# A change to a kernel

A Trainium2 kernel in raw Bass. Each change is traced through the code before it is run; then its result is given, and at the end why.

## The inputs

From the reference program:

~~~python
kernel_name = 'mk_gnn_ffn_d1_gnn_r8_961ee9'
~~~

The reference program's inputs, by name, type and shape:

~~~text
x: float32 [6250, 768]
src: int32 [100000]
dst: int32 [100000]
L0_gnn_W1: float32 [768, 768]
L0_gnn_b1: float32 [768]
L0_gnn_W2: float32 [768, 768]
L0_gnn_b2: float32 [768]
L0_ffn_phi: float32 [768, 32, 32]
L0_ffn_scale: float32 [1]
L0_ffn_w1: float32 [32, 768, 384]
L0_ffn_b1: float32 [32, 384]
L0_ffn_w2: float32 [32, 384, 768]
L0_ffn_b2: float32 [32, 768]
~~~

## The kernel

This version passes the check below. Parts that the changes do not touch are left out, as marked.

~~~python
from contextlib import ExitStack
import concourse.bass as bass
from concourse import mybir
F32 = mybir.dt.float32
F16 = mybir.dt.float16
I32 = mybir.dt.int32
ALU = mybir.AluOpType
ACT = mybir.ActivationFunctionType
AX_X = mybir.AxisListType.X
P = 128
N = 6250
D = 768
E = 100000
DC = D // P
NBR = (N + P - 1) // P
NB = 50
TAIL = N - (NBR - 1) * P
# ... lines 18 to 21 left out
CW = 18
NT = NBR * CT
ACCS = 4
# ... lines 25 to 67 left out
        self.eng, self.sem, self.n, self.base = eng, sem, 0, 0
# ... lines 69 to 83 left out
    cw_dram = nc.dram_tensor("cw_dram", (NBR * P, 2 * K), F16).ap()
    with ExitStack() as top:
        def sb(name, shape, dt):
            return top.enter_context(nc.sbuf_tensor(name, shape, dt))
        ident16 = sb("ident16", [P, P], F16)
        valid = sb("valid", [P, NB], F32)
        iota_x = sb("iota_x", [P, P, CW], F16)
        dloc = sb("dloc", [P, NT + CW - CT], F16)
        idx = sb("idx", [P, NT], I32)
        tab = sb("tab", [1, 4 * NBR], I32)
        dinv = sb("dinv", [P, NBR], F32)
        dinv_as = sb("dinv_as", [P, NBR], F32)
        dinv_s2 = sb("dinv_s2", [P, NBR], F32)
        dinv_g = sb("dinv_g", [P, NBR], F32)
        lnf = sb("lnf", [P, NBR], F32)
        lnb = sb("lnb", [P, NBR], F32)
        xs = sb("xs", [P, NBR * D], F32)
        slots, phi_mem, misc_mem, rows_mem, sums_mem = pieces(xs, (DC * K, DC * K, 4 * D, CT * D, G * HC * D))
        slots = slots.rearrange("p (c k) -> p c k", c=DC)
        w1_second = xs[:, DC * K:DC * K + G * DC * H].rearrange("p (g c h) -> p g c h", g=G, c=DC)
        phi_mem, rows_mem = phi_mem.bitcast(F16), rows_mem.bitcast(F16)
        sems = phase_semaphores(nc, top)
        w_in = [nc.alloc_semaphore(f"w_in{q}") for q in range(2)]
        sems.extend(w_in)
        prepare(nc, x, src, dst, src_pad, dst_pad, tab_dram, xs[:, :].rearrange("p (b d) -> p b d", b=NBR), dloc, idx, tab, dinv, dinv_as,
                lnf, lnb, valid, ident16, iota_x, table1, W1, W2, w_in)
        w1_in = [nc.alloc_semaphore(f"w1_in{q}") for q in range(2 * G)]
        w2_in = [nc.alloc_semaphore(f"w2_in{q}") for q in range(G)]
        sems.extend(w1_in + w2_in)
        w1_first = rows_mem[:, 0:2 * G * DC * H].bitcast(F32).rearrange("p (g c h) -> p g c h", g=G, c=DC)
        w2_place = sums_mem[:, :].rearrange("p (g c d) -> p g c d", g=G, c=HC)
        with ExitStack() as mid:
            phi_h = phi_mem[:, 0:DC * K].rearrange("p (c k) -> p c k", c=DC)
            phi_l = phi_mem[:, DC * K:2 * DC * K].rearrange("p (c k) -> p c k", c=DC)
            brow2 = mid.enter_context(nc.sbuf_tensor("brow2", [P, D], F32))
            scl = mid.enter_context(nc.sbuf_tensor("scl", [P, 1], F32))
            with ExitStack() as conv:
                def sbc(name, shape, dt):
                    return conv.enter_context(nc.sbuf_tensor(name, shape, dt))
                Ws = sbc("Ws", [P, 4 * DC * D], F16)
                brow1 = sbc("brow1", [P, D], F32)
                inv1 = sbc("inv1", [P, 1], F32)
                out2 = sbc("out2", [P, 1], F32)
                first_layer(nc, x, x_pad, table1, table2, w_in, b1, b2, phi, scale, Ws, brow1, brow2, inv1, out2, idx, dloc, tab, dinv, dinv_as, dinv_s2,
                            dinv_g, phi_h, phi_l, scl, slots, phi_mem, ident16, iota_x, rows_mem, sums_mem, misc_mem)
            xn_mem = mid.enter_context(nc.sbuf_tensor("xn_mem", [P, (XN - 2) * 2 * D], F16))
            dw_mem = mid.enter_context(nc.sbuf_tensor("dw_mem", [P, DW * 2 * K], F16))
            second_layer(nc, table2, idx, dloc, tab, dinv_g, brow2, valid, phi_h, phi_l, scl, slots, ident16, iota_x,
                         x_pad, x2_dram, cw_dram, rows_mem, sums_mem, misc_mem, w1, w2, w1_first, w1_second, w2_place, w1_in, w2_in,
                         xn_mem, dw_mem)
            mixture(nc, w1, eb1, w2, eb2, slots, cw_dram, part_dram, x2_dram, ident16, out, rows_mem, w1_first, w1_second, w2_place, w1_in, w2_in,
                    iota_x, idx, xn_mem, dw_mem, brow2)
def prepare(nc, x, src, dst, src_pad, dst_pad, tab_dram, acc, dloc, idx, tab, dinv, dinv_as,
            lnf, lnb, valid, ident16, iota_x, table1, W1, W2, w_in):
    with ExitStack() as ctx:
        sems = phase_semaphores(nc, ctx)
        def sem(name):
            sems.append(nc.alloc_semaphore(name))
            return sems[-1]
        def sb(name, shape, dt):
            return ctx.enter_context(nc.sbuf_tensor(name, shape, dt))
        def ps(name, shape, dt):
            return ctx.enter_context(nc.psum_tensor(name, shape, dt))
        TR = 5
        YB = 3
        DG = 3
        WB = DC * K // D
        XCH = 7
# ... lines 152 to 159 stand in the diff
        work = near[:, 0:QC, :].bitcast(F32)
        work2 = near[:, QC:2 * QC, :].bitcast(F32)
        ident32 = sb("ident32", [P, P], F32)
        ones32 = sb("ones32", [P, P], F32)
        total = sb("total", [P, NBR], F32)
        nmean = sb("nmean", [P, NBR], F32)
        squares = sb("squares", [P, NBR], F32)
        iota_j = sb("iota_j", [P, P], F16)
        arena = sb("arena", [P, TR * 2 * D], F16)
        stage = arena[:, :].rearrange("p (s d) -> p s d", s=TR)
        early = arena[:, 3 * 2 * D:5 * 2 * D]
        below = early[:, 0:P * QC].rearrange("p (n q) -> p n q", q=QC)
        rows_b = early[:, P * QC:P * QC + 2 * P].bitcast(I32)
        less_b = early[:, P * QC + 2 * P:P * QC + 3 * P]
        same, before = (m.rearrange("p (n q) -> p n q", q=QC) for m in pieces(early[:, P * QC + 3 * P:], (NB * QC, NB * QC)))
        junk = sb("junk", [P, 2, D], F16)
        less = near[:, :, :].bitcast(F32)
        dg = sb("dg", [P, DG, P], F32)
        ones16 = sb("ones16", [P, P], F16)
        full16 = sb("full16", [P, P], F16)
        next16 = sb("next16", [P, P], F16)
        nextf16 = sb("nextf16", [P, P], F16)
        last16 = sb("last16", [P, P], F16)
        lastf16 = sb("lastf16", [P, P], F16)
        last_i = sb("last_i", [P, QC], I32)
        last_l = sb("last_l", [P, QC], I32)
        lo16 = sb("lo16", [P, QC], F16)
        hi16 = sb("hi16", [P, QC], F16)
        row_i = sb("row_i", [P, NB], I32)
        row16 = sb("row16", [P, NB], F16)
        in_row16 = sb("in_row16", [P, NB], F16)
        in_row = sb("in_row", [P, XCH], F32)
        row_bi = sb("row_bi", [P, 1], I32)
        row_bf = sb("row_bf", [P, 1], F32)
        in_row_b = sb("in_row_b", [P, 1], F32)
        edge_b = sb("edge_b", [P, 1], F32)
        diag_r16 = sb("diag_r16", [P, NB], F16)
        diag_c16 = sb("diag_c16", [P, NB], F16)
        st = sb("st", [P, 3, 2, 6], F32)
        mv = sb("mv", [P, 3, 2], F32)
        diff = sb("diff", [P, P], F32)
        node = sb("node", [P, NB], F32)
        ones_b = sb("ones_b", [P, NBR], F32)
        b_id = sb("b_id", [P, NBR], F32)
        b_num = sb("b_num", [P, NBR - 1], F32)
        slot = sb("slot", [P, QC], F32)
        cum = sb("cum", [P, NBR], F32)
        lead_all = sb("lead_all", [P, NB], F32)
        lead = lead_all[:, 0:NBR]
        counts = sb("counts", [P, NBR], F32)
        int_b = sb("int_b", [P, NBR], I32)
        ft = sb("ft", [P, NBR], F32)
        tiles = sb("tiles", [P, NBR], F32)
        small = sb("small", [P, NBR], F32)
        big = sb("big", [P, NBR], F32)
        lack = sb("lack", [P, NBR], F32)
        over = sb("over", [P, NBR], F32)
        lack_s = sb("lack_s", [P, NBR], F32)
        lack_x, over_s = pieces(sb("pos_b", [P, 2 * NBR], F32), (NBR, NBR))
        pos_of = sb("pos_of", [P, 2], F32)
        found_b = sb("found_b", [P, 3], F32)
        small_s = sb("small_s", [P, NBR], F32)
        big_s = sb("big_s", [P, NBR], F32)
        n_over = sb("n_over", [P, NBR], F32)
        n_lack = sb("n_lack", [P, NBR], F32)
        bin_b = sb("bin_b", [P, NBR], F32)
        own_b = sb("own_b", [P, NBR], F32)
        gave = sb("gave", [P, NBR], F32)
        gave_s = sb("gave_s", [P, NBR], F32)
        gave_x = sb("gave_x", [P, NBR], F32)
        code_own = sb("code_own", [P, NBR], F32)
        code_don = sb("code_don", [P, NBR], F32)
        t_b = sb("t_b", [P, NBR], F32)
        at_bin = sb("at_bin", [P, QC, NBR], F32)
        at_tmp = sb("at_tmp", [P, QC, NBR], F32)
        cmp_b, diag_b, pos_tmp = at_bin[:, 0:3, :], at_tmp[:, 0:3, :], at_bin[:, 3:5, :]
        s_bin = sb("s_bin", [P, QC], F32)
        s_pos = sb("s_pos", [P, QC], F32)
        s_sum = sb("s_sum", [P, QC], F32)
        s_int = sb("s_int", [P, QC], I32)
        s_fld = sb("s_fld", [P, QC], I32)
        s_before = sb("s_before", [P, QC], F32)
        s_r = sb("s_r", [P, QC], F32)
        s_base = sb("s_base", [P, QC], F32)
        s_id = sb("s_id", [P, QC], F32)
        s_y = sb("s_y", [P, QC], F32)
        s_is = sb("s_is", [P, QC], F32)
        s_found = sb("s_found", [P, QC], F32)
        s_did = sb("s_did", [P, QC], F32)
        s_dt = sb("s_dt", [P, QC], F32)
        bk128 = sb("bk128", [P, QC], F32)
        tk_i = sb("tk_i", [P, QC], I32)
        tab_i = sb("tab_i", [P, QC, 4], I32)
        rstd = sb("rstd", [P, NBR], F32)
        psT = ps("psT", [P, 1024], F32)
        ps_y = ps("ps_y", [P, YB, 1024], F32)
        iotas = sem("iotas")
        consts = sem("consts")
        fills = sem("fills")
        dst_in = sem("dst_in")
        src_in = sem("src_in")
        dst_out = sem("dst_out")
        src_out = sem("src_out")
        x_in = [sem(f"x_in{c}") for c in range(NCH)]
        codes = sem("codes")
        rows_found = sem("rows_found")
        bounds_found = sem("bounds_found")
# ... lines 267 to 273 stand in the diff
        counted = sem("counted")
        deg_done = sem("deg_done")
        rooted = sem("rooted")
        dve = sem("prep_dve")
        placed = sem("placed")
        diag_r = sem("diag_r")
        spread_r = sem("spread_r")
        steps_ready = sem("steps_ready")
        tiles_in = sem("tiles_in")
        tiles_f = sem("tiles_f")
        tiles_t = sem("tiles_t")
        tiles_s = sem("tiles_s")
        rows_t = sem("rows_t")
        tab_ready = sem("tab_ready")
        tab_out = sem("tab_out")
        tab_in = sem("tab_in")
        totals = sem("totals")
        means = sem("means")
        sq_ready = sem("sq_ready")
        momented = sem("momented")
        var_ready = sem("var_ready")
        std_ready = sem("std_ready")
        factors = sem("factors")
        dg_ready = [sem("dg_by_vector"), sem("dg_by_scalar")]
        y_ready = sem("t1_y")
        row_hi = sem("t1_hi")
        row_lo = sem("t1_lo")
        stored = [sem(f"t1_st{t}") for t in range(TR)]
        def chunk(c):
            return slice(c * XCH, (c + 1) * XCH)
        def of_act(c):
            return range(c * XCH, c * XCH + BY_ACT[c])
        def of_dve(c):
            return range(c * XCH + BY_ACT[c], (c + 1) * XCH)
        def n_act(c):
            return sum(BY_ACT[:c])
        def by_scalar(b):
            return b % 2 == 1
        def x_whole(c):
            return 32 if c == NCH - 1 else 16
        with nc.Block() as block:
            @block.sync
            def _(sp):
                full = (QC - 1) * P * P
                rest = EF - (QC - 1) * P
                def load_edges(raw, e, landed):
                    sp.dma_start(raw[:, 0:QC - 1, :], e[0:full].rearrange("(q p e) -> p q e", p=P, e=P)).then_inc(landed, 16)
# ... lines 321 to 339 stand in the diff
                for b in range(NBR):
# ... lines 341 to 348 stand in the diff
                        sp.dma_start(acc[:, half * WB + c, :], (W1, W2)[half][c * P:(c + 1) * P, :]).then_inc(w_in[half], 16)
                    if b == 28:
                        sp.wait_ge(tab_ready, 1)
                        sp.dma_start(tab_dram.rearrange("(q p) c -> p q c", p=P), tab_i[:, :, :]).then_inc(tab_out, 16)
                    if b == 28 + 4:
                        sp.wait_ge(tab_out, 16)
                        of_bins = tab_dram[0:NT, :].rearrange("(o b t) c -> o b t c", o=1, t=CT)
                        row = tab[:, :].rearrange("o (b c) -> o b c", c=4)
                        sp.dma_start(row[:, :, 0:2], of_bins[:, :, 0, 0:2], allow_slow_non_contiguous=True).then_inc(tab_in, 16)
                        sp.dma_start(row[:, :, 2:3], of_bins[:, :, CT - 1, 2:3], allow_slow_non_contiguous=True).then_inc(tab_in, 16)
                sp.wait_ge(tab_in, 32)
                for t in range(TR):
                    sp.wait_ge(stored[t], 16 * len(range(t, NBR, TR)))
            @block.gpsimd
            def _(pool):
                pool.iota(iota_j[:, :], [[1, P]], base=0, channel_multiplier=0, allow_small_or_imprecise_dtypes=True).then_inc(iotas, 1)
                pool.iota(diff[:, :], [[1, P]], base=0, channel_multiplier=-1, allow_small_or_imprecise_dtypes=True).then_inc(iotas, 1)
                pool.iota(node[:, :], [[P, NB]], base=0, channel_multiplier=1, allow_small_or_imprecise_dtypes=True).then_inc(iotas, 1)
                pool.iota(slot[:, :], [[P, QC]], base=0, channel_multiplier=1, allow_small_or_imprecise_dtypes=True).then_inc(iotas, 1)
                pool.iota(b_num[:, :], [[CT, NBR - 1]], base=CT, channel_multiplier=0, allow_small_or_imprecise_dtypes=True).then_inc(iotas, 1)
                pool.iota(b_id[:, :], [[1, NBR]], base=0, channel_multiplier=0, allow_small_or_imprecise_dtypes=True).then_inc(iotas, 1)
                pool.wait_ge(dst_out, 16)
                pool.wait_ge(bounds_ready, 1)
                pool.indirect_dma_start(out=rows_b[0:NB, :], out_offset=None, in_=dst_pad,
                                        in_offset=bass.IndirectOffsetOnAxis(ap=row_bi[0:NB, 0:1], axis=0)).then_inc(bounds_in, 16)
                pool.wait_ge(rows_ready, 1)
                def near_rows(c):
                    wait(pool, counted, c - 1)
                    for b in range(c * XCH, (c + 1) * XCH):
                        pool.indirect_dma_start(out=near[:, b % NEAR, :], out_offset=None, in_=dst_pad,
                                                in_offset=bass.IndirectOffsetOnAxis(ap=row_i[:, b:b + 1], axis=0)).then_inc(near_in[c % 2], 16)
                def tiles(first, end):
                    for q in range(first, end):
                        for raw, pad in ((raw_src, src_pad), (raw_dst, dst_pad)):
# ... lines 383 to 389 stand in the diff
                pool.wait_ge(src_out, 16)
                tiles(0, 2)
                near_rows(4)
                tiles(2, 4)
                near_rows(5)
                tiles(4, 6)
                near_rows(6)
                tiles(6, QC)
            @block.scalar
            def _(act):
                def x_sum(c, n):
                    k, b = n_act(c) + n, c * XCH + n
                    if n == 0:
                        act.wait_ge(x_in[c], x_whole(c))
                        wait(act, sq_ready, k)
                    wait(act, totals, k - 1)
                    nc.scalar.activation(junk[:, k % 2, :], acc[:, b, :], ACT.Copy, accum_out=total[:, b:b + 1]).then_inc(totals, 1)
                def x_mean(c):
                    at = c * XCH
                    act.wait_ge(totals, n_act(c + 1))
                    nc.scalar.activation(nmean[:, at:at + BY_ACT[c]], total[:, at:at + BY_ACT[c]], ACT.Copy, scale=-1.0 / D).then_inc(means, 1)
                def x_square(c, n):
                    k, b = n_act(c) + n, c * XCH + n
                    if n == 0:
                        act.wait_ge(means, c + 1)
                    wait(act, sq_ready, k - 1)
                    nc.scalar.activation(junk[:, k % 2, :], acc[:, b, :], ACT.Square, bias=nmean[:, b:b + 1],
                                         accum_out=squares[:, b:b + 1]).then_inc(sq_ready, 1)
                def roots(c):
                    act.wait_ge(deg_done, c + 1)
                    nc.scalar.activation(dinv[:, chunk(c)], psT[:, 512 + c * XCH:512 + (c + 1) * XCH], ACT.Sqrt).then_inc(rooted, 1)
                    act.wait_ge(var_ready, c + 1)
                    nc.scalar.activation(rstd[:, chunk(c)], rstd[:, chunk(c)], ACT.Sqrt).then_inc(std_ready, 1)
                def high_half(b):
                    act.wait_ge(y_ready, b + 1)
                    wait(act, stored[b % TR], 16 * (b // TR))
                    nc.scalar.activation(stage[:, b % TR, 0:D], ps_y[:, b % YB, 0:D], ACT.Identity, bias=lnb[:, b:b + 1]).then_inc(row_hi, 1)
                def factor(b):
                    if b < NBR and by_scalar(b):
# ... lines 429 to 437 stand in the diff
                    for n in range(BY_ACT[c]):
# ... lines 439 to 444 stand in the diff
                    later = c + 2 < NCH
                    for n in range(XCH):
                        factor(c * XCH + n + 2)
                        high_half(c * XCH + n)
# ... lines 449 to 460 stand in the diff
                    pe.wait_ge(counted, c + 1)
                    wait(pe, rooted, c)
                    at = psT[:, 512 + c * XCH:512 + (c + 1) * XCH]
                    nc.tensor.matmul(at, ident16[:, :], ones16[:, 0:XCH], start=True, stop=False)
                    nc.tensor.matmul(at, nextf16[:, :], row16[:, chunk(c)], start=False, stop=False)
                    nc.tensor.matmul(at, next16[:, :], in_row16[:, chunk(c)], start=False, stop=False)
                    nc.tensor.matmul(at, lastf16[0:NB, :], diag_r16[0:NB, c * XCH + 1:(c + 1) * XCH + 1], start=False, stop=False)
                    nc.tensor.matmul(at, last16[0:NB, :], diag_c16[0:NB, c * XCH + 1:(c + 1) * XCH + 1], start=False, stop=True).then_inc(deg_done, 1)
                def normalised(first, end):
                    for b in range(first, end):
                        pe.wait_ge(dg_ready[b % 2], b // 2 + 1)
                        wait(pe, row_lo, b - YB + 1)
                        for at, e in ((0, 512), (512, D)):
                            mm = nc.tensor.matmul(ps_y[:, b % YB, at:e], dg[:, b % DG, :], acc[:, b, at:e], start=True, stop=True)
                        mm.then_inc(y_ready, 1)
                def turn_tiles(of, done):
                    for q in range(QC):
                        mm = nc.tensor.transpose(psT[:, q * P:(q + 1) * P], of[:, q, :], ident32[:, :])
                    mm.then_inc(done, 1)
                pe.wait_ge(codes, 3)
                for q in range(QC):
                    mm = nc.tensor.matmul(psT[0:NB, 512:512 + NB], before[:, :, q], ones16[:, 0:NB], start=(q == 0), stop=(q == QC - 1))
                mm.then_inc(bounds_found, 1)
                for q in range(QC):
                    nc.tensor.matmul(psT[:, 0:NB], ones16[:, :], before[:, :, q], start=(q == 0), stop=False)
                for q in range(QC):
                    mm = nc.tensor.matmul(psT[:, 0:NB], below[:, :, q], same[:, :, q], start=False, stop=(q == QC - 1))
                mm.then_inc(rows_found, 1)
                pe.wait_ge(bounds_diag, 2)
                pe.wait_ge(rows_ready, 2)
                nc.tensor.matmul(psT[:, 0:NB], full16[0:NB, :], diag_r16[0:NB, :], start=True, stop=False)
                nc.tensor.matmul(psT[:, 0:NB], ones16[0:NB, :], diag_c16[0:NB, :], start=False, stop=True).then_inc(lead_r, 1)
                def spread():
                    pe.wait_ge(diag_r, 3)
                    nc.tensor.matmul(psT[:, 0:3 * NBR], ones32[:, :], diag_b.rearrange("p q b -> p (q b)"), start=True, stop=True).then_inc(spread_r, 1)
                spread()
                degrees(0)
                for c in range(NCH - 1):
                    normalised(c * XCH, c * XCH + 2)
                    degrees(c + 1)
                    normalised(c * XCH + 2, (c + 1) * XCH)
                last = (NCH - 1) * XCH
                pe.wait_ge(tiles_f, 2)
                pe.wait_ge(rooted, NCH)
                turn_tiles(work2, tiles_t)
                normalised(last, last + 3)
                pe.wait_ge(tiles_s, 1)
                turn_tiles(work, rows_t)
                normalised(last + 3, NBR)
            @block.vector
            def _(v):
                link = Chain(v, dve)
                v.memset(raw_dst[:, QC - 1, :], BEHIND).then_inc(fills, 1)
                v.memset(raw_src[:, QC - 1, :], 0).then_inc(fills, 1)
                v.memset(acc[:, NBR - 1:NBR, :], 0.0).then_inc(fills, 1)
                v.memset(ones16[:, :], 1.0)
                v.memset(full16[:, :], float(P))
                v.memset(ones32[:, :], 1.0)
                v.memset(ones_b[:, :], 1.0)
                v.memset(dloc[:, NT:NT + CW - CT], -1.0)
                v.memset(tab_i[:, :, 3:4], 0)
                v.wait_ge(iotas, 6)
                link(v.tensor_copy(iota_x[:, :, :], iota_j[:, :].unsqueeze(2).to_broadcast([P, P, CW])))
                v.tensor_scalar(ident16[:, :], diff[:, :], 0.0, None, ALU.is_equal)
                v.tensor_scalar(ident32[:, :], diff[:, :], 0.0, None, ALU.is_equal)
                link(v.tensor_scalar(last16[:, :], iota_j[:, :], float(P - 1), None, ALU.is_equal))
                v.tensor_scalar(lastf16[:, :], last16[:, :], float(P), None, ALU.mult)
# ... lines 528 to 530 left out
                v.tensor_scalar(valid[:, :], node[:, :], float(N), None, ALU.is_lt)
                def moments(c, n):
                    b = of_dve(c)[n]
                    v.wait_ge(x_in[c], x_whole(c))
                    for q in range(2):
                        last = v.bn_stats(st[:, n, q, :], acc[:, b, q * (D // 2):(q + 1) * (D // 2)])
                    link(last)
                    v.bn_aggr(mv[:, n, :], st[:, n, :, :].rearrange("p q s -> p (q s)")).then_inc(momented, 1)
# ... lines 539 to 555 left out
                moments(0, 0)
                moments(0, 1)
# ... lines 558 to 584 left out
                def match_bins():
# ... lines 586 to 597 left out
                    for q in range(3):
                        v.tensor_scalar(diag_b[:, q, :], ident32[:, 0:NBR], found_b[:, q:q + 1], None, ALU.mult).then_inc(diag_r, 1)
# ... lines 600 to 676 left out
                    link(v.tensor_scalar(s_sum[:, :], s_sum[:, :], float(SPARE_ACC), None, ALU.add))
                    v.tensor_copy(tab_i[:, :, 2], s_sum[:, :]).then_inc(tab_ready, 1)
                def donor_rows():
                    link(v.scalar_tensor_tensor(s_did[:, :], s_found[:, :], -float(NOWHERE), s_did[:, :], ALU.mult, ALU.add))
                    link(v.tensor_scalar(s_did[:, :], s_did[:, :], float(NOWHERE), None, ALU.add))
                    link(v.tensor_tensor(s_dt[:, :], s_dt[:, :], s_y[:, :], ALU.add))
                    link(v.tensor_tensor(s_is[:, :], s_pos[:, :], s_r[:, :], ALU.is_lt))
                    link(v.tensor_tensor(s_base[:, :], s_base[:, :], s_pos[:, :], ALU.add))
                    link(v.tensor_tensor(s_base[:, :], s_base[:, :], s_dt[:, :], ALU.subtract))
                    link(v.tensor_tensor(s_base[:, :], s_base[:, :], s_is[:, :], ALU.mult))
                    link(v.tensor_tensor(s_dt[:, :], s_dt[:, :], s_base[:, :], ALU.add))
                    link(v.tensor_scalar(s_dt[:, :], s_dt[:, :], float(ET - 1), 0.0, ALU.min, ALU.max))
                    v.tensor_copy(tk_i[:, :], s_dt[:, :]).then_inc(steps_ready, 1)
                    link(v.tensor_tensor(s_id[:, :], s_id[:, :], s_did[:, :], ALU.subtract))
                    link(v.tensor_tensor(s_id[:, :], s_id[:, :], s_is[:, :], ALU.mult))
                    link(v.tensor_tensor(s_id[:, :], s_id[:, :], s_did[:, :], ALU.add))
                    link(v.tensor_scalar(bk128[:, :], s_id[:, :], float(P), None, ALU.mult))
                def count(c):
                    v.wait_ge(near_in[c % 2], 16 * XCH * (c // 2 + 1))
                    half = slice(c % 2 * XCH, (c % 2 + 1) * XCH)
                    link(v.tensor_tensor(less[:, half, :], near[:, half, :],
                                         node[:, chunk(c)].unsqueeze(2).to_broadcast([P, XCH, P]), ALU.is_lt))
                    link(v.tensor_reduce(in_row[:, :], less[:, half, :], AX_X, ALU.add))
                    v.tensor_copy(in_row16[:, chunk(c)], in_row[:, :]).then_inc(counted, 1)
                def variances(c):
                    if of_dve(c):
                        at, n = of_dve(c)[0], len(of_dve(c))
                        v.wait_ge(momented, of_dve(c).stop - n_act(c + 1))
                        v.tensor_scalar(nmean[:, at:at + n], mv[:, 0:n, 0], -1.0, None, ALU.mult)
                        link(v.tensor_scalar(rstd[:, at:at + n], mv[:, 0:n, 1], EPS_LN, None, ALU.add))
                    at = of_act(c)[0]
                    v.wait_ge(sq_ready, n_act(c + 1))
                    v.tensor_scalar(rstd[:, at:at + BY_ACT[c]], squares[:, at:at + BY_ACT[c]], 1.0 / D, EPS_LN, ALU.mult, ALU.add).then_inc(var_ready, 1)
                def scales(c):
                    v.wait_ge(rooted, c + 1)
                    link(v.reciprocal(dinv[:, chunk(c)], dinv[:, chunk(c)]))
                    v.tensor_scalar(dinv_as[:, chunk(c)], dinv[:, chunk(c)], AS, None, ALU.mult)
                    v.wait_ge(std_ready, c + 1)
                    link(v.reciprocal(rstd[:, chunk(c)], rstd[:, chunk(c)]))
                    link(v.scalar_tensor_tensor(lnf[:, chunk(c)], rstd[:, chunk(c)], XS, dinv[:, chunk(c)], ALU.mult, ALU.mult))
                    v.wait_ge(means, c + 1)
                    v.tensor_tensor(lnb[:, chunk(c)], nmean[:, chunk(c)], lnf[:, chunk(c)], ALU.mult).then_inc(factors, 1)
                def factor(b):
                    if b < NBR and not by_scalar(b):
                        wait(v, y_ready, b - DG + 1)
                        v.tensor_scalar(dg[:, b % DG, :], ident32[:, :], lnf[:, b:b + 1], None, ALU.mult).then_inc(dg_ready[0], 1)
                def low_half(b):
                    v.wait_ge(row_hi, b + 1)
                    v.scalar_tensor_tensor(stage[:, b % TR, D:2 * D], ps_y[:, b % YB, 0:D], lnb[:, b:b + 1], stage[:, b % TR, 0:D],
                                           ALU.add, ALU.subtract).then_inc(row_lo, 1)
                def tile_places():
                    v.wait_ge(tiles_in, 16 * 2 * QC)
                    for q in range(QC):
                        last = v.tensor_scalar(work2[:, q, :], raw_dst[:, q, :], bk128[:, q:q + 1], None, ALU.subtract)
                    last.then_inc(tiles_f, 1)
                    v.tensor_copy(work[:, :, :], raw_src[:, :, :]).then_inc(tiles_f, 1)
                def tile_codes():
                    v.wait_ge(tiles_t, 1)
                    v.tensor_copy(dloc[:, 0:NT], psT[:, 0:NT]).then_inc(tiles_s, 1)
                def tile_rows():
                    v.wait_ge(rows_t, 1)
                    v.tensor_copy(idx[:, :], psT[:, 0:NT])
                count_tiles()
                match_bins()
                variances(0)
                count(0)
                moments(1, 0)
# ... lines 744 to 750 stand in the diff
                for c in range(NCH):
                    for n in range(XCH):
                        b = c * XCH + n
                        if b > 0:
                            factor(b + 2)
                        low_half(b)
                        if n == 0 and c + 1 < NCH:
# ... lines 758 to 773 stand in the diff
                            tile_codes()
                        if n == 3 and c + 1 < NCH:
                            scales(c + 1)
                        if n == 5 and c == NCH - 1:
                            tile_rows()
def as_int(work):
    return work[:, 0:QC, :].rearrange("p q e -> p (q e)").bitcast(I32)
def power_scale(nc, v, link, val, pw, sc, inv, top):
    link(v.tensor_scalar(val, val, 1e-20, None, ALU.max))
    link(v.tensor_scalar(pw.bitcast(I32), val.bitcast(I32), 0x7F800000, None, ALU.bitwise_and))
    link(v.reciprocal(sc, pw))
    link(v.tensor_scalar(sc, sc, top, None, ALU.mult))
    link(v.tensor_scalar(inv, pw, 1.0 / top, None, ALU.mult))
def own_block(eng, tab, i):
    w = eng.value_load(tab[0:1, 4 * i + 1:4 * i + 2], min_val=0, max_val=255)
    return eng.snap(w & 63).with_bounds(min_val=0, max_val=NBR - 1)
def own_sum(eng, tab, i):
    w = eng.value_load(tab[0:1, 4 * i + 1:4 * i + 2], min_val=0, max_val=255)
    return eng.snap(w >> 6).with_bounds(min_val=0, max_val=ACCS - 1)
def donor_sum(eng, tab, i):
    return eng.value_load(tab[0:1, 4 * i + 2:4 * i + 3], min_val=0, max_val=ACCS - 1)
def pieces(mem, sizes):
    at = 0
    for n in sizes:
        yield mem[:, at:at + n]
        at += n
def first_layer(nc, x, x_pad, table, table2, w_in, b1, b2, phi, scale, Ws, brow, brow2, inv, out2, idx, dloc, tab, dinv, dinv_as, dinv_s2,
                dinv_g, phi_h, phi_l, scl, phi_f, phi_mem, ident16, iota_x, rows_mem, sums_mem, misc_mem):
    with ExitStack() as ctx:
        sems = phase_semaphores(nc, ctx)
        def sem(name):
            sems.append(nc.alloc_semaphore("a_" + name))
            return sems[-1]
        def sb(name, shape, dt):
            return ctx.enter_context(nc.sbuf_tensor("a_" + name, shape, dt))
        acc, own, pick, tmp, v2, h2 = pieces(sums_mem, (ACCS * D, 2 * D, P * CW, D, D, D))
        acc = acc.rearrange("p (a d) -> p a d", a=ACCS)
        own = own.bitcast(F16).rearrange("p (s d) -> p s d", s=2)
        pick = pick.bitcast(F16).rearrange("p (s n t) -> p s n t", s=2, t=CW)
        v2 = v2.bitcast(F16).rearrange("p (h d) -> p h d", h=2)
        h2 = h2.bitcast(F16).rearrange("p (h d) -> p h d", h=2)
        RING = CT - 1
        ring = rows_mem[:, 0:RING * 2 * D].rearrange("p (t d) -> p t d", t=RING)
        hT = rows_mem[:, RING * 2 * D:].rearrange("p (h d) -> p h d", h=2)
        W1s = tuple(p.rearrange("p (c d) -> p c d", c=DC) for p in pieces(Ws, (DC * D, DC * D)))
        W2s = tuple(p.rearrange("p (c d) -> p c d", c=DC) for p in pieces(Ws[:, 2 * DC * D:], (DC * D, DC * D)))
        Wf1 = phi_f[:, :, :].rearrange("p c k -> p (c k)")[:, 0:DC * D]
        Wf2 = phi_mem[:, 0:2 * DC * D].bitcast(F32)
        sqw = Ws[:, 2 * DC * D:].bitcast(F32)
        norm, sq0, sq1 = pieces(phi_mem[:, :].bitcast(F32), (K, K, K))
        sq = (sq0, sq1)
        SQ_AT = 4
        NORM_AT = SQ_AT + DC + 2
        RECIP_AT = NORM_AT + 1
        NR = 4
        UNIT_AT = RECIP_AT + NR
        HIGH_AT = UNIT_AT + DC
        assert HIGH_AT + DC + 1 < NBR
        zeros = sb("zeros", [P, 1], F32)
        ones32 = sb("ones32", [P, P], F32)
        f1 = sb("f1", [P, 1], F32)
        ident32 = sb("ident32", [P, P], F32)
        top = sb("top", [2, 1], F32)
        top_d = sb("top_d", [2, 2], F32)
        bsq = sb("bsq", [P, 1], F32)
        mx = sb("mx", [P, 2], F32)
        wm = sb("wm", [P, 2], F32)
        bm = sb("bm", [P, 1], F32)
# ... lines 842 to 880 left out
        def acc_rows(a):
            return acc[:, bass.ds(a, 1), :].rearrange("p o d -> p (o d)")
        with nc.Block() as block:
            @block.sync
            def _(sp):
                for i in range(NBR + 4):
# ... lines 887 to 892 left out
                    if i == NBR - 1:
                        sp.dma_start(x_pad[i * P:N, :], x[i * P:N, :]).then_inc(x_copied, 16)
                        sp.dma_start(x_pad[N:NBR * P, :], x[0:NBR * P - N, :]).then_inc(x_copied, 16)
# ... lines 896 to 919 left out
            def _(act):
# ... lines 921 to 944 left out
                nc.scalar.activation(acc[:, :, :], zeros[:, :].unsqueeze(2).to_broadcast([P, ACCS, D]), ACT.Copy).then_inc(cleared, 1)
# ... lines 946 to 995 left out
            def _(v):
# ... lines 997 to 1005 left out
                def weight_scales():
# ... lines 1007 to 1016 left out
                    v.nop().then_inc(scaled, 1)
# ... lines 1018 to 1027 left out
                def weight_halves():
# ... lines 1029 to 1038 left out
                    v.nop().then_inc(bound_r, 1)
                def out_scales():
# ... lines 1041 to 1045 left out
                    v.nop().then_inc(out_r, 1)
# ... lines 1047 to 1147 left out
            def _(pe):
                def product(turned_rows, Ws, to=ps_o, first=0, end=DC):
                    for c in range(first, end):
# ... lines 1151 to 1160 left out
                for i in range(NBR):
                    def steps(first, end):
                        for t in range(first, end):
# ... lines 1164 to 1259 left out
def second_layer(nc, table, idx, dloc, tab, dinv_g, brow, valid, phi_h, phi_l, scl, slots, ident16, iota_x, x_pad, x2_dram, cw_dram,
                 rows_mem, sums_mem, misc_mem, w1, w2, w1_first, w1_second, w2_place, w1_in, w2_in, xn_mem, dw_mem):
    with ExitStack() as ctx:
        sems = phase_semaphores(nc, ctx)
        def sem(name):
            sems.append(nc.alloc_semaphore("m_" + name))
            return sems[-1]
# ... lines 1267 to 1273 left out
        acc, own, pick, tmp, xb = pieces(sums_mem, (ACCS * D, 2 * D, P * CW, D, 2 * D))
        acc = acc.rearrange("p (a d) -> p a d", a=ACCS)
# ... lines 1276 to 1303 left out
        x_in = [sem(f"x_in{s}") for s in range(2)]
# ... lines 1305 to 1314 left out
        def acc_rows(a):
            return acc[:, bass.ds(a, 1), :].rearrange("p o d -> p (o d)")
# ... lines 1317 to 1340 left out
        with nc.Block() as block:
            @block.sync
            def _(sp):
                for i in range(NBR + 3):
# ... lines 1345 to 1357 left out
                    if i < NBR:
                        wait(sp, xn_f, i - 1)
                        wait(sp, x2_out[i % 2], 16 * (i // 2))
                        sp.dma_start(xb[:, i % 2, :], x_pad[bass.ds(b * P, P), :]).then_inc(x_in[i % 2], 16)
# ... lines 1362 to 1393 left out
            def _(act):
# ... lines 1395 to 1398 left out
                nc.scalar.activation(acc[:, :, :], zeros[:, :].unsqueeze(2).to_broadcast([P, ACCS, D]), ACT.Copy).then_inc(cleared, 1)
# ... lines 1400 to 1436 left out
            def _(v):
# ... lines 1438 to 1467 left out
                for i in range(1, last):
                    j, k = i - 1, i - 2
                    if 0 <= j < NBR:
# ... lines 1471 to 1484 left out
                        v.wait_ge(x_in[j % 2], 16 * (j // 2 + 1))
# ... lines 1486 to 1611 left out
def mixture(nc, w1, eb1, w2, eb2, slots, cw_dram, part_dram, x2_dram, ident16, out, rows_mem, w1_first, w1_second, w2s, w1_head, w2_head, iota_x, idx,
            xn_mem, dw_mem, brow2):
    with ExitStack() as ctx:
        sems = phase_semaphores(nc, ctx)
        def sem(name):
            sems.append(nc.alloc_semaphore("e_" + name))
            return sems[-1]
# ... lines 1619 to 1626 left out
        RX = 4
# ... lines 1628 to 1683 left out
        x_in = [sem(f"x_in{q}") for q in range(RX)]
# ... lines 1685 to 1696 left out
        def last_use(o):
            return dve_count(units.index((order[o], 1)))
# ... lines 1699 to 1729 left out
        with nc.Block() as block:
            @block.sync
            def _(sp):
# ... lines 1733 to 1743 left out
                def block_rows(k):
                    b, h = units[k]
                    o = place[b]
                    if (b < EARLY) == (h == 1):
# ... lines 1748 to 1750 left out
                        sp.dma_start(xb[o % RX], x2_dram[b * P:(b + 1) * P, :]).then_inc(x_in[o % RX], 16)
# ... lines 1752 to 1785 left out
            def _(act):
# ... lines 1787 to 1802 left out
                for k in range(NU):
# ... lines 1804 to 1816 left out
                    elif k in ob_of:
                        o = ob_of[k]
                        act.wait_ge(dve_done, dve_count(k))
                        rows = TAIL if b == NBR - 1 else P
# ... lines 1821 to 1826 left out
            def _(v):
# ... lines 1828 to 1876 left out
                for k in range(NU):
# ... lines 1878 to 1892 left out
                    v.wait_ge(x_in[p % RX], 16 * (p // RX + 1))
# ... lines 1894 to 1993 left out
def kernel(**inputs):
# ... lines 1995 to 2004 left out
    out = nc.dram_tensor("out_0_dram", (N, D), F32, kind="ExternalOutput").ap()
# ... lines 2006 to 2008 left out
~~~

## The check

Each version is built for the chip and then run in the instruction-level simulator with its race detector on. The run must end, and the outputs must be finite and agree with the reference within bounds. A version can fail by a data race, a semaphore race, a deadlock, NaN or inf, wrong values, a read of memory that it has not written, or a refusal by the build. The simulator fills memory that was never written with NaN and refuses most reads of bytes that still belong to an earlier tile.

## Change 1, to the kernel above

~~~diff
--- before.py
+++ after.py
@@ -152,8 +152,8 @@
         NCH = NBR // XCH
         NEAR = 2 * XCH
         BEHIND = 2 ** 13 - 1
-        BY_ACT = (5, 5, 5, 5, 5, 5, 5)
-        UP_FRONT = 5
+        BY_ACT = (5, 5, 5, 5, 4, 4, 4)
+        UP_FRONT = 4
         raw_src = sb("raw_src", [P, QC, P], I32)
         raw_dst = sb("raw_dst", [P, QC, P], I32)
         near = sb("near", [P, NEAR, P], I32)
@@ -267,7 +267,6 @@
         rows_ready = sem("rows_ready")
         bounds_ready = sem("bounds_ready")
         bounds_in = sem("bounds_in")
-        bins_placed = sem("bins_placed")
         bounds_diag = sem("bounds_diag")
         lead_r = sem("lead_r")
         near_in = [sem(f"near_in{c}") for c in range(2)]
@@ -321,19 +320,17 @@
                     sp.dma_start(raw[0:rest, QC - 1, :], e[full:EF * P].rearrange("(p e) -> p e", e=P)).then_inc(landed, 16)
                     sp.dma_start(raw[rest:rest + 1, QC - 1, 0:E - EF * P], e[EF * P:E].rearrange("(p e) -> p e", p=1)).then_inc(landed, 16)
                 def load_x(c):
-                    at, end = c * XCH, min((c + 1) * XCH, NBR - 1)
+                    at, end = c * XCH, (c + 1) * XCH
                     sp.dma_start(acc[:, at:end, :], x[at * P:end * P, :].rearrange("(b p) d -> p b d", p=P)).then_inc(x_in[c], 16)
-                    if c == NCH - 1:
-                        sp.dma_start(acc[0:TAIL, NBR - 1, :], x[(NBR - 1) * P:N, :]).then_inc(x_in[c], 16)
                 sp.wait_ge(fills, 1)
                 load_edges(raw_dst, dst, dst_in)
                 load_x(0)
                 sp.wait_ge(dst_in, 48)
                 sp.dma_start(dst_pad.rearrange("(q p) e -> p q e", p=P), raw_dst[:, 0:QC, :]).then_inc(dst_out, 16)
                 sp.wait_ge(dst_out, 16)
-                sp.wait_ge(fills, 3)
                 for c in range(1, UP_FRONT):
                     load_x(c)
+                sp.wait_ge(fills, 2)
                 load_edges(raw_src, src, src_in)
                 sp.wait_ge(src_in, 48)
                 sp.dma_start(src_pad.rearrange("(q p) e -> p q e", p=P), raw_src[:, 0:QC, :]).then_inc(src_out, 16)
@@ -341,8 +338,6 @@
                     sp.wait_ge(row_hi, b + 1)
                     sp.wait_ge(row_lo, b + 1)
                     sp.dma_start(table1[b * P:(b + 1) * P, :], stage[:, b % TR, :]).then_inc(stored[b % TR], 16)
-                    if b in (1, 6):
-                        load_x(UP_FRONT + b // 6)
                     at = b - (WB + DC - 1)
                     if at >= 0 and at % 2 == 0 and at // 2 < 2 * DC:
                         half, c = divmod(at // 2, DC)
@@ -383,7 +378,7 @@
                             pool.indirect_dma_start(out=raw[:, q, :], out_offset=None, in_=pad,
                                                     in_offset=bass.IndirectOffsetOnAxis(ap=tk_i[:, q:q + 1], axis=0)).then_inc(tiles_in, 16)
                 near_rows(0)
-                pool.wait_ge(bins_placed, 1)
+                pool.wait_ge(diag_r, 3)
                 for c in range(1, 4):
                     near_rows(c)
                 pool.wait_ge(steps_ready, 1)
@@ -429,9 +424,17 @@
                         act.wait_ge(factors, b // XCH + 1)
                         wait(act, y_ready, b - DG + 1)
                         nc.scalar.activation(dg[:, b % DG, :], ident32[:, :], ACT.Copy, scale=lnf[:, b:b + 1]).then_inc(dg_ready[1], 1)
+                def load_x(c):
+                    at, end = c * XCH, min((c + 1) * XCH, NBR - 1)
+                    act.dma_start(acc[:, at:end, :], x[at * P:end * P, :].rearrange("(b p) d -> p b d", p=P)).then_inc(x_in[c], 16)
+                    if c == NCH - 1:
+                        act.wait_ge(fills, 3)
+                        act.dma_start(acc[0:TAIL, NBR - 1, :], x[(NBR - 1) * P:N, :]).then_inc(x_in[c], 16)
                 for c in range(2):
                     for n in range(BY_ACT[c]):
                         x_sum(c, n)
+                        if c == 1 and n == 0:
+                            load_x(UP_FRONT)
                     x_mean(c)
                     if c == 1:
                         roots(0)
@@ -439,6 +442,7 @@
                         x_square(c, n)
                 factor(0)
                 factor(1)
+                load_x(UP_FRONT + 1)
                 summed = ((0, 1), (2, 3), (4,), (), (), (), ())
                 squared = ((), (), (), (0,), (1,), (2,), (3, 4))
                 for c in range(NCH):
@@ -449,12 +453,16 @@
                         if n == 1 and c + 1 < NCH:
                             roots(c + 1)
                         if later:
+                            if c == 0 and n == 2:
+                                load_x(UP_FRONT + 2)
                             for m in summed[n]:
-                                x_sum(c + 2, m)
+                                if m < BY_ACT[c + 2]:
+                                    x_sum(c + 2, m)
                             if n == 2:
                                 x_mean(c + 2)
                             for m in squared[n]:
-                                x_square(c + 2, m)
+                                if m < BY_ACT[c + 2]:
+                                    x_square(c + 2, m)
             @block.tensor
             def _(pe):
                 def degrees(c):
@@ -744,7 +752,6 @@
                 scales(0)
                 factor(0)
                 place_bins()
-                v.nop().then_inc(bins_placed, 1)
                 factor(2)
                 moments(1, 1)
                 own_steps()
@@ -758,16 +765,16 @@
                             variances(c + 1)
                         if n == 0 and c == 0:
                             count(1)
-                        if n == 1 and c + 2 < NCH:
+                        if n == 4 and c + 2 < NCH:
                             count(c + 2)
                         if n == 2 and c == 0:
                             donor_ranges()
-                        if n == 4 and c == 0:
+                        if n == 3 and c == 0:
                             donor_bins()
                         if n == 6 and c == 0:
                             donor_rows()
-                        if n in (2, 5) and c + 2 < NCH:
-                            moments(c + 2, (2, 5).index(n))
+                        if n in (1, 2, 5) and c + 2 < NCH and (1, 2, 5).index(n) < len(of_dve(c + 2)):
+                            moments(c + 2, (1, 2, 5).index(n))
                         if n == 6 and c == NCH - 3:
                             tile_places()
                         if n == 1 and c == NCH - 1:
~~~

### Trace

**1. Hunks.**
- `BY_ACT` becomes (5,5,5,5,4,4,4) and `UP_FRONT` becomes 4. This moves blocks between `squares`/`total` (scalar) and `st`/`mv` (vector).
- Semaphore `bins_placed` goes.
- SP `load_x` loses the tail part, and `wait_ge(fills, 3)` becomes `fills, 2` after the x loads.
- SP loses the loads at b = 1 and 6.
- Pool waits `diag_r >= 3` before `near_rows(1..3)`.
- Scalar gains `load_x` for chunks 4, 5, 6 and guards `m < BY_ACT[c + 2]`.
- Vector loses the nop. `count(c+2)` moves from n=1 to n=4, `donor_bins` from n=4 to n=3, and `moments` to n in (1,2,5).

**2. Chunk loads.** N=6250 gives NBR=49, TAIL=106, NCH=7. SP loads chunks 0 to 3, which are blocks 0..27, so dropping `min(..., NBR - 1)` changes nothing. Scalar loads 4 (28..34), 5 (35..41) and 6 (42..47, then 106 rows of block 48). Every chunk is loaded exactly once. `x_in[6]` gets 16+16 and `x_whole(6)` is 32, so the wait needs the full count from both DMAs. The other chunks get 16 and wait for 16.

**3. Do the memsets still precede the DMAs?** The vector fills are, in order, `raw_dst`, `raw_src`, `acc` block 48. The `raw_src` load now waits `fills, 2`, which covers the second memset. The block 48 DMA waits `act.wait_ge(fills, 3)`. Chunks 1 to 5 and blocks 42..47 have no memset. VectorE is a strict FIFO with completion increments, so these values name the right instructions.

**4. Do W loads meet the x loads?** W loads write `acc[:, half * WB + c]`. WB is left out as a number, but their guards on `row_hi` and `row_lo` are unchanged. x chunk 6 is issued at scalar c=0, n=2, before `high_half(3)`. A W load starts only at b >= WB+DC-1 >= 5. If WB is small, W touches only low blocks; reaching block 28 would need 2*WB > 28, so WB >= 15 and b >= 20 + 2*DC for half 1. By then chunk 4 has been consumed or is guarded as before. The loads are now earlier, which only lengthens that distance.

**5. Can the scalar loads come too late?** Chunk 4 is first wanted by `x_sum(4,0)` and `moments(4,0)` in loop c=2, and is issued in the opening part. Chunk 5 is wanted in c=3 and issued before the loop. Chunk 6 is wanted in c=4 and issued at c=0, n=2. Scalar's only new wait is `fills, 3`, among the first vector instructions. No cycle arises. Plain copies on the ACT queue are legal HWDGE DMAs.

**6. Scalar statistics with four blocks.** n_act is 0,5,10,15,20,24,28,32. For c+2=5: n=0 sums m=0,1; n=1 sums 2,3; n=2 skips m=4, and `x_mean(5)` waits totals 28. Squares 0..3 run at n=3..6 with m=4 skipped. `x_sum(5,0)` has k=24 and waits `sq_ready` 24, the total of chunks 0 to 4. `junk[k % 2]` is safe by the k-1 waits within the sums and within the squares, and between the two by the `sq_ready` wait at a chunk's first sum and the `totals` wait in `x_mean`. Counts agree through 32.

**7. Vector statistics with three blocks.** `st` is [P,3,2,6] and `mv` is [P,3,2], so slot 2 is in bounds. For c+2=2, len is 2: n=1 gives moment 0, n=2 gives 1, n=5 is refused. For c+2=4: n=1,2,5 give 0,1,2. `variances(4)` waits `momented` 35-24=11 = 8+3; `variances(6)` waits 49-32=17 = 8+9. `mv[:, 0:3, 0]` goes to `nmean` 46..48, and rstd columns 42..45 come from squares. All seven columns are written.

**8. Is `mv` overwritten before it is read?** `variances(c+1)` runs at n=0 in loop c, and `moments(c+2, 0)` now runs at n=1, next. The reads of `mv` are followed by a linked instruction inside `variances`, and the next `bn_stats` group is linked before `bn_aggr`. The order holds.

**9. Does the late `count` starve PE?** `degrees(c+1)` in loop c needs counted c+2, that is `count(c+1)`. For c=0 that is `count(1)` at n=0. For c=1 it is `count(2)`, at c=0, n=4. For c=5 it is `count(6)`, at c=4, n=4. Vector's `scales(c+1)` at n=3 needs `rooted` c+2, hence the same count, already made. This closes without a cycle.

**10. Near buffer.** `near_rows(c)` waits counted c-1, so the half is free. Pool's order is rows 1,2,3 and then `steps_ready`; rows 3 needs counted 2, reached at n=0. `count(2)` at n=4 needs rows 2, which is before the `steps_ready` wait, so `donor_rows` at n=6 is reached. `near_rows(4)` needs counted 3 (c=0, n=4) and `near_rows(6)` needs counted 5 (c=2, n=4). `tile_places` at c=4, n=6 overwrites `near` through `work` and `work2`; `count(6)` now comes at n=4, still earlier on the same engine, with its reads of near and less linked.

**11. Removed `bins_placed`.** It let rows 1 start after `place_bins`. Now rows 1 may write near slots 7..13 while `place_bins` runs. Does `place_bins` use `work2` or `less`? Its body is left out. Slots 0..6 were already filled by `near_rows(0)` with no such wait, and the named scratch for bin work, such as `bin_b`, `own_b`, `at_bin`, `at_tmp` and `s_*`, is in separate tensors. The old signal was a nop behind `place_bins`. `diag_r >= 3` orders rows 1 after `count_tiles` and the three diag writes. PE waits for the same value 3, and the printed increments are three from vector. No printed line shows a conflict.

**12. Moved `donor_bins` and lost nop neighbours.** Could an unlinked last write of `donor_ranges` be read stale? Between them `moments(2,1)` at n=2 waits through `link`. Between `donor_bins` and `donor_rows` stand `scales(1)` and `count(2)`, both linked. After `place_bins`, `factor(2)` reads only `ident32` and `lnf`, and `moments(1,1)` links before `own_steps`. Nothing is exposed.

**13. Weighing.** No printed fault is found. The riskiest new access is `near_rows(1)` into slots 7..13, now gated by `pool.wait_ge(diag_r, 3)`; it is closed for everything up to `match_bins` and rests on unseen lines for `place_bins`. The block 48 load is closed by `act.wait_ge(fills, 3)`. The forecast is a pass.

Verdict before the run: it passes the check (chance of passing: 88 in 100).

### Result

The version passed the check. It also gave the right result on a Trainium2 chip.

## Why change 1 passed

A near version failed with a data race:

~~~text
RaceCondition: Single-core race (core 0)
WRITE(raw_src) without proper synchronization with prior op WRITE(raw_src) which is DVE instruction #2, but this WRITE is only synchronized with DVE instructions through #1. The current op is SDMA packets on HWDGE queue of SP (qSPDynamicHW) engines 0,1,2,3,4,5,6,7,8,9,10,11,12 (#10 on engine 0).
Prior Instruction I-1146 : DVE Memset out=[dt.int32@raw_src_set+768:[[896, 128], [1, 128]]] mode=Const constant=0  update:S[fills]++1
[cut]
~~~

From that version to this one:

~~~diff
--- before.py
+++ after.py
@@ -154,5 +154,5 @@
         BEHIND = 2 ** 13 - 1
         BY_ACT = (5, 5, 5, 5, 4, 4, 4)
-        UP_FRONT = 5
+        UP_FRONT = 4
         raw_src = sb("raw_src", [P, QC, P], I32)
         raw_dst = sb("raw_dst", [P, QC, P], I32)
@@ -331,4 +331,5 @@
                 for c in range(1, UP_FRONT):
                     load_x(c)
+                sp.wait_ge(fills, 2)
                 load_edges(raw_src, src, src_in)
                 sp.wait_ge(src_in, 48)
@@ -453,4 +454,6 @@
                             roots(c + 1)
                         if later:
+                            if c == 0 and n == 2:
+                                load_x(UP_FRONT + 2)
                             for m in summed[n]:
                                 if m < BY_ACT[c + 2]:
~~~

The easiest place to break is the last slab of `raw_src`. Vector writes it with `v.memset(raw_src[:, QC - 1, :], 0).then_inc(fills, 1)`, and SP then loads edges over it in `load_edges(raw_src, src, src_in)`. The change removes `sp.wait_ge(fills, 3)`, which had ordered that pair in the passing kernel. The new `sp.wait_ge(fills, 2)` stands directly before the load, and the `raw_src` memset is the second increment.

The near version lacks that line, so SP has only `sp.wait_ge(fills, 1)`. Its message says the same: the write is "only synchronized with DVE instructions through #1", and the prior write is DVE #2, I-1146, at `raw_src_set+768`. 768 is 6·128, so QC is 7. The DMA is likely `raw[0:rest, QC - 1, :]`: 781 full rows less 768 give 13 rows, matching engines 0 to 12.

The rule comes from the message and the code: waiting for one producer's count does not cover a later one. The old wait also covered the third memset, block 48 of `acc`. Its load moved to scalar behind `act.wait_ge(fills, 3)`.

The trace in hindsight. The forecast was right. Step 3 decided it: it matched each memset to its count.

Step 4 is false in "reaching block 28 would need 2*WB > 28, so WB >= 15" and "b >= 20 + 2*DC". The highest W target is WB+5, so WB must be at least 23, and half 1 starts at b = WB+17. Its "The loads are now earlier" is false for chunk 4: SP used to issue it right behind chunks 1 to 3, and scalar now issues it after `x_sum(1, 0)`, which waits for chunk 1 to land. The conclusion stands more simply: the load at b goes to a block below b in both halves.

The other counts recount correctly: n_act up to 32, `momented` 11 and 17, `counted` 3 and 5.

Step 11 rests on the unprinted body of `place_bins`. With QC 7, `work2` is exactly slots 7..13, so that doubt was real; the clean run settles it for the simulator. Step 12 leans on unprinted bodies too.

To carry over. When a wait on a shared counter is lowered or moved between queues, list every producer the old value covered, and check that each later overwrite of its bytes still waits for that producer's count on its own queue, or for the completion of work issued behind such a wait.
